# A change to a kernel

A Trainium2 kernel in Tile. Each change is traced through the code before it is run; then its result is given, and at the end why.

## The inputs

The reference program's inputs, by name, type and shape:

~~~text
L0_attn_X: float32 [4, 512, 512]
L0_attn_ln_w: float32 [512]
L0_attn_ln_b: float32 [512]
L0_attn_W_in: float32 [512, 1536]
L0_attn_W_out: float32 [512, 512]
L0_ffn_gate_w: float32 [512, 64]
L0_ffn_bias: float32 [64]
L0_ffn_w_gate: float32 [64, 512, 192]
L0_ffn_w_up: float32 [64, 512, 192]
L0_ffn_w_down: float32 [64, 192, 512]
L0_ffn_ws_gate: float32 [512, 192]
L0_ffn_ws_up: float32 [512, 192]
L0_ffn_ws_down: float32 [192, 512]
~~~

## The kernel

This version passes the check below. Parts that the changes do not touch are left out, as marked.

~~~python
import math
from contextlib import ExitStack
import concourse.bass as bass
import concourse.tile as tile
from concourse import mybir
from concourse.masks import make_identity
from concourse._compat import with_exitstack
F32 = mybir.dt.float32
BF = mybir.dt.bfloat16
U32 = mybir.dt.uint32
I32 = mybir.dt.int32
AF = mybir.ActivationFunctionType
ALU = mybir.AluOpType
AX = mybir.AxisListType
P = 128
B, S, D = 4, 512, 512
T = B * S
NT = T // P
TPB = S // P
DC = D // P
H, DH = 16, 32
HG = P // DH
NC = H // HG
ROT = DH // 2
E, K, F = 64, 6, 192
G, KG = 8, 4
EG = E // G
FH = F // 2
CAP = 96
NEG, BIG = -3.0e38, 3.0e38
EPS = 1e-5
SA, SB = 12, 8
XW = D + E
WS, WX = 2, 3
FT = F // 3
GA = 6
LN2 = math.log(2.0)
W_SCALE = 0.25 * 2.5
class Pieces:
    def __init__(self):
        self.left, self.deferred, self.later = [], [], []
    def add(self, pieces):
        self.left.extend(pieces)
    def take(self):
        if self.left:
            self.left.pop(0)[1]()
    def short(self):
        if self.left and self.left[0][0] < 1.0:
            self.take()
    def long(self, keep=0):
        if sum(p[0] >= 1.0 for p in self.left) > keep:
            self.short()
            self.take()
    def flush(self, n=0):
        todo, self.deferred = self.deferred + self.later[:n], []
        del self.later[:n]
        for go in todo:
            go()
    def all(self):
        while self.left:
            self.take()
            self.flush()
        self.flush(len(self.later))
@with_exitstack
def macaron_kernel(ctx: ExitStack, tc: tile.TileContext, X, ln_w, ln_b, W_in, W_out, gate_w, bias,
                   w_gate, w_up, w_down, ws_gate, ws_up, ws_down, rope, out):
    nc = tc.nc
    X = X.flatten_outer_dims()
    out = out.flatten_outer_dims()
    const = ctx.enter_context(tc.tile_pool(name="const", bufs=1))
    small = ctx.enter_context(tc.tile_pool(name="small", bufs=4))
    xp = ctx.enter_context(tc.tile_pool(name="xp", bufs=1))
    late = ctx.enter_context(tc.tile_pool(name="late", bufs=1))
    wp = ctx.enter_context(tc.tile_pool(name="wp", bufs=WS))
    shelf = xp.tile([P, 9, D], F32, tag="shelf", name="shelf")
    def row_tile(t):
        return shelf[:, t, :] if t < 9 else xp.tile([P, D], F32, tag=f"x{t}", name=f"x{t}")
    dram = ctx.enter_context(tc.tile_pool(name="dram", bufs=1, space=bass.MemoryType.DRAM))
    gw = const.tile([P, DC, E], F32, name="gw")
    nc.scalar.dma_start(gw, gate_w.rearrange("(p c) e -> p c e", c=DC))
    bias_h = const.tile([P, E], F32, name="bias_h")
    nc.scalar.dma_start(bias_h, bias.partition_broadcast(P))
    nc.gpsimd.tensor_scalar(bias_h, bias_h, 0.5, None, ALU.add)
    wsgu = const.tile([P, 2, DC, F], F32, name="wsgu")
    wsd = const.tile([FH, 2, D], F32, name="wsd")
    lnw_b = const.tile([P, D], F32, name="lnw_b")
    lnb_b = const.tile([P, D], F32, name="lnb_b")
    rope_sb = const.tile([P, TPB, 2 * ROT], F32, name="rope_sb")
    ident = const.tile([P, P], F32, name="ident")
    make_identity(nc, ident)
    ones = const.tile([P, P], BF, name="ones")
    nc.gpsimd.memset(ones, 1.0)
    before = const.tile([P, P], BF, name="before")
    nc.gpsimd.affine_select(out=before, in_=ones, compare_op=ALU.is_gt, fill=0.0, base=0,
                            pattern=[[1, P]], channel_multiplier=-1)
    ones8 = const.tile([P, G, G], F32, name="ones8")
    nc.gpsimd.memset(ones8, 1.0)
    lower = const.tile([P, G, G], F32, name="lower")
    nc.gpsimd.affine_select(out=lower, in_=ones8, compare_op=ALU.is_gt, fill=0.0, base=0,
                            pattern=[[1, G], [-1, G]], channel_multiplier=0)
    digit_a = const.tile([P, SA, EG], BF, name="digit_a")
    nc.gpsimd.iota(digit_a, pattern=[[1, SA], [0, EG]], base=1, channel_multiplier=0,
                   allow_small_or_imprecise_dtypes=True)
    digit_b = const.tile([P, SB, EG], BF, name="digit_b")
    nc.gpsimd.iota(digit_b, pattern=[[1, SB], [0, EG]], base=0, channel_multiplier=0,
                   allow_small_or_imprecise_dtypes=True)
    part_1 = const.tile([P, 1], F32, name="part_1")
    nc.gpsimd.iota(part_1, pattern=[[0, 1]], base=1, channel_multiplier=1, allow_small_or_imprecise_dtypes=True)
    part_2 = const.tile([P, 1], F32, name="part_2")
    nc.gpsimd.iota(part_2, pattern=[[0, 1]], base=1 + P, channel_multiplier=1, allow_small_or_imprecise_dtypes=True)
    dump = const.tile([P, 1], F32, name="dump")
    nc.gpsimd.iota(dump, pattern=[[0, 1]], base=T + 1, channel_multiplier=1, allow_small_or_imprecise_dtypes=True)
    same = const.tile([CAP, EG], BF, name="same")
    sel = const.tile([CAP, SB, SA, SB], BF, name="sel")
    pick = const.tile([P, NC, P], F32, name="pick")
    with tc.tile_pool(name="once", bufs=1) as once:
        pick1 = once.tile([P, NC, P], F32, name="pick1")
# ... lines 118 to 123 left out
        eyes = once.tile([CAP, EG, SA], BF, name="eyes")
# ... lines 125 to 128 left out
        band = once.tile([CAP, SA], BF, name="band")
# ... lines 130 to 133 left out
    zero = const.tile([P, XW], F32, name="zero")
    nc.gpsimd.memset(zero, 0.0)
    def row_stats(rows, mv=None):
        mv = small.tile([P, len(rows), 2], F32, tag=f"mv{len(rows)}", name="mv") if mv is None else mv
        for i, r in enumerate(rows):
            st = small.tile([P, 6], F32, tag="st", name="st")
            nc.vector.bn_stats(st, r)
            nc.vector.bn_aggr(mv[:, i, :], st)
        return mv
    def rsqrt(v, n):
        c, rs = (small.tile([P, n], F32, tag=f"{t}{n}", name=t) for t in ("c", "rs"))
        half = small.tile([P, n], I32, tag=f"half{n}", name="half")
        nc.vector.tensor_single_scalar(half, v.bitcast(I32), 1, ALU.arith_shift_right)
        nc.vector.tensor_scalar(rs.bitcast(I32), half, -1.0, float(0x5f3759df), ALU.mult, ALU.add)
        for k in range(3):
            nc.vector.scalar_tensor_tensor(c, rs, -0.5, rs, ALU.mult, ALU.mult)
            nc.vector.tensor_mul(c, c, v)
            nc.vector.scalar_tensor_tensor(rs, c, 1.5, rs, ALU.add, ALU.mult)
            if k == 0:
                yield
        return rs
    def norm_stats(mv, n):
        v = small.tile([P, n], F32, tag=f"v{n}", name="v")
        nc.vector.tensor_scalar(v, mv[:, :, 1], EPS, None, ALU.add)
        return (yield from rsqrt(v, n))
    def both_stats(mv, n):
        v = small.tile([P, 2, n], F32, tag=f"vv{n}", name="vv")
        nc.vector.tensor_scalar(v[:, 0], mv[:, :, 1], EPS, None, ALU.add)
        nc.vector.tensor_scalar(v[:, 1], mv[:, :, 1], 1.0 + EPS, EPS * EPS, ALU.mult, ALU.add)
        return (yield from rsqrt(v.rearrange("p w n -> p (w n)"), 2 * n))
    def transposed(dst, src, n, w, rows, pool, copy):
        ps = pool.tile([P, 512], F32, tag="ps", name="ps_t")
        view = ps[:w, :n * rows].rearrange("p (c r) -> p c r", c=n)
        for c in range(n):
            nc.tensor.transpose(view[:, c, :], src[:, c * w:(c + 1) * w], ident[:rows, :rows])
        return copy(dst, view)
    def gate_up(bT, weights, rows, psum, pool, bufs):
        gu = psum.tile([P, 512], F32, tag="ps", name="gu")
        for c in range(DC):
            nc.tensor.matmul(gu[:rows, :2 * F].rearrange("p (w f) -> p w f", w=2),
                             lhsT=bT[:, c, :], rhs=weights[:, :, c, :], start=c == 0, stop=c == DC - 1)
        sg, h = pool(bufs)
        nc.scalar.activation(sg[:rows], gu[:rows, 0:F], AF.Tanh, scale=0.5)
        def products():
            nc.vector.scalar_tensor_tensor(sg[:rows], sg[:rows], 1.0, gu[:rows, 0:F], ALU.add, ALU.mult)
            nc.vector.tensor_mul(h[:rows], sg[:rows], gu[:rows, F:2 * F])
            return h
        return products
    xn_d = [dram.tile([T + P, XW], F32, tag=f"xn_d{i}", name=f"xn_d{i}") for i in range(2)]
    total = [[dram.tile([T + P, D], F32, tag=f"total{i}{j}", name=f"total{i}{j}") if (i, j) != (1, 0) else out
              for j in range(2)] for i in range(2)]
    def clear(layer, tiles):
        done = [nc.sync.dma_start(total[layer][1][t * P:(t + 1) * P, :], zero[:, :D]).ins for t in tiles]
        if NT in tiles:
            done.append(nc.sync.dma_start(xn_d[layer][T:T + P, :], zero).ins)
            if layer == 0:
                done.append(nc.sync.dma_start(total[layer][0][T:T + P, :], zero[:, :D]).ins)
                done += [nc.sync.dma_start(total[layer][0][t * P:(t + 1) * P, :], zero[:, :D]).ins
                         for t in range(NT - TPB, NT)]
        return done
    SENT = mybir.DependencyInfo(mybir.DependencyClass.Sync, mybir.DependencyReason.DATA)
    loaded = {}
    def load_pair(layer, n, extra):
        at = (n + (0 if layer else WS)) % (WS + WX + layer)
        if at == WS + WX:
            both = xp.tile([P, 9, D], F32, tag="shelf", name="w").rearrange("p k d -> p (k d)")
            gu, dn = both[:, :4 * DC * F], both[:, 4 * DC * F:]
        else:
            pool = extra if at >= WS else wp
            gu = pool.tile([P, 4 * DC * F], F32, tag="wgu", name="w")
            dn = pool.tile([P, 3 * D], F32, tag="wd", name="w")
        wg, wu = gu.rearrange("p (w t c f) -> w p t c f", w=2, t=2, c=DC)
        wd = dn.rearrange("p (k d) -> p k d", k=3)
        two = slice(2 * n, 2 * n + 2)
        loaded[layer, n] = (wg, wu, wd)
        return [lambda: nc.sync.dma_start(wg, w_gate[two].rearrange("t (p c) f -> p t c f", c=DC)),
                lambda: nc.sync.dma_start(wu, w_up[two].rearrange("t (p c) f -> p t c f", c=DC)),
                lambda: nc.sync.dma_start(wd, w_down[two].rearrange("t f d -> (t f) d").rearrange("(p k) d -> p k d", k=3))]
    def load_now(*args):
        for go in load_pair(*args):
            go()
    class Route:
        def __init__(self, layer):
            self.layer = layer
            self.before_g = const.tile([P, E], BF, tag=f"before{layer}", name="before_g")
            nc.vector.memset(self.before_g, 0.0)
            self.acc = const.tile([CAP, G, 2 * SB, EG], BF, tag="acc", name="acc")
            self.en = const.tile([CAP, E], U32, tag="en", name="en")
            self.stats, self.xn, self.xT, self.lgs, self.h, self.hT = {}, {}, {}, {}, {}, {}
            self.M, self.Ms, self.AV, self.late = {}, {}, {}, []
        def use(self, rp, psT, psM, xn_bufs, dig_bufs=1, last=False):
            self.rp, self.psT, self.psM, self.last = rp, psT, psM, last
            self.xn_bufs, self.dig_bufs, self.xp = xn_bufs, dig_bufs, (late, TPB)
        def begin(self, g, xs, tiles=range(TPB)):
            for _ in self.ready(g, row_stats([xs[i] for i in tiles]), tiles):
                pass
        def ready(self, g, mv, tiles=range(TPB)):
            n = len(tiles)
            rs = yield from norm_stats(mv, n)
            off = small.tile([P, n], F32, tag=f"off{n}", name="off")
            self.begun = nc.vector.scalar_tensor_tensor(off, mv[:, :, 0], -1.0, rs, ALU.mult, ALU.mult).ins
            for k, i in enumerate(tiles):
                self.stats[g, i] = rs[:, k:k + 1], off[:, k:k + 1]
        def row(self, g, xs, i):
            t = g * TPB + i
            xn = self.rp.tile([P, D], F32, tag="xn", name="xn", bufs=self.xn_bufs)
            rs, off = self.stats.pop((g, i))
            nc.scalar.activation(xn.rearrange("p (c q) -> p q c", c=DC), xs[i].rearrange("p (q c) -> p q c", c=DC),
                                 AF.Identity, scale=rs, bias=off)
            nc.sync.dma_start(xn_d[self.layer][t * P:(t + 1) * P, 0:D], xn)
            self.xn[g, i] = xn
        def turn(self, g, i):
            xT = self.xp[0].tile([P, DC, P], F32, tag="xT", name="xT", bufs=self.xp[1])
            transposed(xT, self.xn.pop((g, i)), DC, P, P, self.psT, nc.scalar.copy)
            self.xT[g, i] = xT
        def score(self, g, i):
            lg = self.psM.tile([P, 512], F32, tag="ps", name="lg")
            for c in range(DC):
                nc.tensor.matmul(lg[:, :E], lhsT=self.xT[g, i][:, c, :], rhs=gw[:, c, :],
                                 start=c == 0, stop=c == DC - 1)
            if g not in self.lgs:
                self.lgs[g] = self.rp.tile([P, TPB, E], F32, tag="lgs", name="lgs")
            nc.scalar.activation(self.lgs[g][:, i, :], lg[:, :E], AF.Tanh, scale=0.5)
        def choose(self, g):
            for _ in self.choices(g):
                pass
        def choices(self, g):
            rp, tanhs = self.rp, self.lgs[g]
            sb = rp.tile([P, TPB, E], F32, tag="sb", name="sb", bufs=1)
# ... lines 263 to 265 left out
            m1 = rp.tile([P, TPB * G, 4], F32, tag="m1", name="m1", bufs=1)
            m2 = rp.tile([P, TPB * G, 4], F32, tag="m2", name="m2", bufs=1)
            mt = rp.tile([P, TPB * G, 2], F32, tag="mt", name="mt", bufs=1)
# ... lines 269 to 276 left out
            grp = rp.tile([P, TPB, G], F32, tag="grp", name="grp")
# ... lines 278 to 280 left out
            gt = rp.tile([P, TPB, G, G], F32, tag="gt", name="gt", bufs=1)
            eq = rp.tile([P, TPB, G, G], F32, tag="eq", name="eq", bufs=1)
# ... lines 283 to 290 left out
            rank = rp.tile([P, TPB, G], F32, tag="rank", name="rank")
            nc.vector.tensor_reduce(rank, gt, AX.X, ALU.add)
            inn = rp.tile([P, TPB * G], F32, tag="inn", name="inn")
            off = rp.tile([P, TPB * G], F32, tag="off", name="off")
# ... lines 295 to 299 left out
            sx = rp.tile([P, TPB, E + 8 - K], F32, tag="gt", name="sx", bufs=1)
# ... lines 301 to 306 left out
            top = rp.tile([P, TPB, 8], F32, tag="top", name="top")
# ... lines 308 to 310 left out
            sy = rp.tile([P, TPB, E + 8 - K], F32, tag="eq", name="sy", bufs=1)
# ... lines 312 to 314 left out
            M = rp.tile([P, TPB, E], BF, tag="M", name="M", bufs=2 - self.layer)
            nc.vector.tensor_tensor(M, sx[:, :, :E], sy[:, :, :E], ALU.not_equal)
            Ms = rp.tile([P, TPB, E], BF, tag="Ms", name="Ms", bufs=2 - self.layer)
# ... lines 318 to 324 left out
            wt = rp.tile([P, TPB, E], F32, tag="sb", name="wt", bufs=1)
            nc.vector.scalar_tensor_tensor(wt, tanhs, 1.0, M, ALU.add, ALU.mult)
            den = rp.tile([P, TPB], F32, tag="den", name="den")
# ... lines 328 to 332 left out
        def count(self, g):
            rp, M, Ms = self.rp, self.M.pop(g), self.Ms.pop(g)
            pp = self.psM.tile([P, 512], F32, tag="ps", name="pp")
# ... lines 336 to 339 left out
            q = rp.tile([P, TPB, E], I32, tag="eq", name="q", bufs=1)
            nc.vector.tensor_copy(q, ppv)
            nc.vector.tensor_single_scalar(q, q, SB.bit_length() - 1, ALU.arith_shift_right)
            lo = rp.tile([P, TPB, E], BF, tag="lo", name="lo", bufs=1)
            nc.vector.scalar_tensor_tensor(lo, q, -float(SB), ppv, ALU.mult, ALU.add)
            nc.vector.scalar_tensor_tensor(M, ppv, float(CAP), M, ALU.is_lt, ALU.mult)
            hv = rp.tile([P, TPB, E], BF, tag="hv", name="hv", bufs=1)
            nc.vector.scalar_tensor_tensor(hv, q, 1.0, M, ALU.add, ALU.mult)
            self.hv, self.lo = hv, lo
        def digits(self, g, i):
            rp, n = self.rp, 2
            hi, lo = [t[:, i:i + n, :].rearrange("p t (g e) -> p (t g) e", g=G) for t in (self.hv, self.lo)]
            V = rp.tile([P, n * G, 2, SB * EG], BF, tag="V", name="V", bufs=self.dig_bufs)
            nc.vector.tensor_tensor(V[:, :, 1, :].rearrange("p t (b e) -> p t b e", b=SB),
                                    lo.unsqueeze(2).to_broadcast([P, n * G, SB, EG]),
                                    digit_b.unsqueeze(1).to_broadcast([P, n * G, SB, EG]), ALU.is_equal)
            A = rp.tile([P, n * G, SA, EG], BF, tag="A", name="A", bufs=self.dig_bufs)
            nc.vector.tensor_tensor(A, hi.unsqueeze(2).to_broadcast([P, n * G, SA, EG]),
                                    digit_a.unsqueeze(1).to_broadcast([P, n * G, SA, EG]), ALU.is_equal)
            self.AV[g, i] = A, V
        def tokens(self, g, i):
            V = self.AV[g, i][1]
            for j, part in enumerate((part_1, part_2)):
                r = slice(j * G, (j + 1) * G)
                nc.scalar.activation(V[:, r, 0, :], V[:, r, 1, :], AF.Copy, scale=part)
        def spread(self, g, i, psum=None):
            (A, V), n, h = self.AV.pop((g, i)), 2, G // 2
            for k in range(2):
                o = (psum or self.psM).tile([P, 512], F32, tag="ps", name="o")
                ov = o[:CAP].rearrange("p (g w e) -> p g w e", g=h, e=EG)
                for q in range(h):
                    for j in range(n):
                        r = j * G + k * h + q
                        nc.tensor.matmul(ov[:, q].rearrange("p w e -> p (w e)"),
                                         lhsT=A[:, r].rearrange("p a e -> p (a e)"),
                                         rhs=V[:, r].rearrange("p w b -> p (w b)"), start=j == 0, stop=j == n - 1)
                to, pair = self.acc[:, k * h:(k + 1) * h], (g * TPB + i) // n
                index_o, which_o = ov[:, :, :SB], ov[:, :, SB:]
                index, which = to[:, :, :SB], to[:, :, SB:]
                if pair == 0:
                    nc.vector.tensor_copy(index, index_o)
                    nc.vector.memset(which, 0.0)
                else:
                    nc.vector.tensor_tensor(index, index_o, index, ALU.add)
                    nc.vector.scalar_tensor_tensor(which, which_o, float(pair), which, ALU.mult, ALU.add)
        def finish(self, psum=None):
            Z = self.rp.tile([CAP, 2, SB, G, EG], BF, tag="Z", name="Z", bufs=1)
            nc.vector.tensor_tensor(Z.rearrange("p v b g e -> p (v b) g e"), self.acc.rearrange("p g w e -> p w g e"),
                                    same.unsqueeze(1).unsqueeze(1).to_broadcast([CAP, 2 * SB, G, EG]), ALU.mult)
            ps = (psum or self.psM).tile([P, 512], F32, tag="ps", name="slots")
            for b in range(SB):
                nc.tensor.matmul(ps[:CAP, :2 * E].rearrange("p (v e) -> p v e", v=2),
                                 lhsT=sel[:, b].rearrange("p a b -> p (a b)"),
                                 rhs=Z[:, :, b].rearrange("p v g e -> p v (g e)"), start=b == 0, stop=b == SB - 1)
            pt = self.rp.tile([CAP, 2, E], F32, tag="pt", name="pt", bufs=1)
            nc.vector.tensor_copy(pt, ps[:CAP, :2 * E].rearrange("p (v e) -> p v e", v=2))
            none = self.rp.tile([CAP, E], F32, tag="none", name="none", bufs=1)
            nc.vector.tensor_scalar(none, pt[:, 0], 0.0, dump[:CAP], ALU.is_equal, ALU.mult)
            nc.vector.scalar_tensor_tensor(pt[:, 0], pt[:, 1], float(2 * P), pt[:, 0], ALU.mult, ALU.add)
            nc.vector.scalar_tensor_tensor(self.en, pt[:, 0], -1.0, none, ALU.add, ALU.add)
        def gate(self, g, i, bufs=None):
            self.h[g, i] = gate_up(self.xT.pop((g, i)), wsgu, P, self.psM, self.hidden, bufs)
            if bufs is None:
                self.product(g, i)
        def hidden(self, bufs):
            if self.last:
                both = late.tile([P, DC, P], F32, tag="xT", name="sg", bufs=TPB).rearrange("p c q -> p (c q)")
                return both[:, :F], both[:, F:2 * F]
            both = late.tile([P, 2, F], F32, tag="sg", name="sg")
            return both[:, 0, :], both[:, 1, :]
        def product(self, g, i):
            self.h[g, i] = self.h[g, i]()
        def turn_h(self, g, i):
            if self.last:
                hT = late.tile([P, DC, P], F32, tag="xT", name="hT", bufs=TPB)[:FH, 0:2, :]
            else:
                hT = late.tile([FH, 2, P], F32, tag="hT", name="hT")
            transposed(hT, self.h.pop((g, i)), 2, FH, P, self.psT, nc.scalar.copy)
            self.hT[g, i] = hT
        def down(self, g, xs, i, store=True):
            t = g * TPB + i
            so = self.psM.tile([P, 512], F32, tag="ps", name="so")
            hT = self.hT.pop((g, i))
            for c in range(2):
                nc.tensor.matmul(so, lhsT=hT[:, c, :], rhs=wsd[:, c, :], start=c == 0, stop=c == 1)
            nc.vector.scalar_tensor_tensor(xs[i], so, 0.25, xs[i], ALU.mult, ALU.add)
            if store:
                self.late.append((total[self.layer][0][t * P:(t + 1) * P, :], xs[i]))
        def store(self):
            for to, tile_ in self.late:
                nc.sync.dma_start(to, tile_)
            self.late = []
    def experts(layer, en, extra, psA, psB, psD, also):
        with ExitStack() as s:
            ep = s.enter_context(tc.tile_pool(name=f"ep{layer}", bufs=2))
            rows = {}
            def load_rows(e):
                xr = ep.tile([CAP, XW], F32, tag="xr", name="xr", bufs=GA + 5)
                nc.gpsimd.indirect_dma_start(
                    out=xr, out_offset=None, in_=xn_d[layer],
                    in_offset=bass.IndirectOffsetOnAxis(ap=en[:, e:e + 1], axis=0))
                rows[e] = xr
            bTs, hTs = {}, {}
            def turn(e):
                bTs[e] = ep.tile([P, DC, CAP], F32, tag="bT", name="bT", bufs=4)
                transposed(bTs[e], rows[e], DC, P, CAP, psA, nc.vector.tensor_copy)
            def hidden(n):
                wg, wu, _ = loaded[layer, n]
                xa, xb = bTs.pop(2 * n), bTs.pop(2 * n + 1)
                both = []
                for w in (wg, wu):
                    ps = psB.tile([P, 512], F32, tag="ps", name="gu")
                    both.append(ps[:, :3 * CAP])
                    g = both[-1].rearrange("p (k r) -> p k r", k=3)
                    for k in range(3):
                        for c in range(DC):
                            for t, x in enumerate((xa, xb)):
                                nc.tensor.matmul(g[t * FT:(t + 1) * FT, k, :], lhsT=w[:, t, c, k::3], rhs=x[:, c, :],
                                                 start=c == 0, stop=c == DC - 1)
                sg = ep.tile([P, 3 * CAP], F32, tag="sg", name="sg")
                hT = ep.tile([P, 3, CAP], F32, tag="hT", name="hT")
                nc.scalar.activation(sg, both[0], AF.Tanh, scale=0.5)
                nc.vector.scalar_tensor_tensor(sg, sg, 1.0, both[0], ALU.add, ALU.mult)
                nc.vector.tensor_mul(hT.rearrange("p k r -> p (k r)"), sg, both[1])
                hTs[n] = hT
            def down(n):
                wd, hT = loaded.pop((layer, n))[2], hTs.pop(n)
                eos = [psD.tile([P, 512], F32, tag="ps", name="eo") for _ in range(2)]
                for c in range(3):
                    for k in range(2):
                        r = slice(k * FT, (k + 1) * FT)
                        nc.tensor.matmul(eos[k][:CAP], lhsT=hT[r, c, :], rhs=wd[r, c, :], start=c == 0, stop=c == 2)
                for k in range(2):
                    e = 2 * n + k
                    ob = ep.tile([CAP, D], F32, tag="ob", name="ob", bufs=4)
                    nc.scalar.activation(ob, eos[k][:CAP], AF.Copy, scale=rows.pop(e)[:, D + e:D + e + 1])
                    nc.gpsimd.indirect_dma_start(
                        out=total[layer][k], in_=ob, in_offset=None,
                        out_offset=bass.IndirectOffsetOnAxis(ap=en[:, e:e + 1], axis=0),
                        compute_op=ALU.add, **(dict(bounds_check=T - 1, oob_is_err=False) if layer and not k else {}))
            for e in range(GA):
                load_rows(e)
            turn(0)
            turn(1)
            for n in range(E // 2 + 1):
# ... lines 485 to 489 left out
                if n < E // 2:
                    hidden(n)
                    if n + WS + WX + layer < E // 2:
                        *gates, below = load_pair(layer, n + WS + WX + layer, extra)
                        for go in gates:
                            go()
                if n > 0:
                    down(n - 1)
                    for go in lasts:
                        go()
                lasts = [below] if n + WS + WX + layer < E // 2 else []
                also(n)
    ctx.enter_context(tc.manual_schedule(engines={mybir.EngineType.PE}))
    xas = {}
    def load(b, i, op=None):
        rows = slice((b * TPB + i) * P, (b * TPB + i + 1) * P)
        if b < B - 1:
            x = row_tile(b * TPB + i)
            nc.sync.dma_start(x, total[0][0][rows, :])
            xas.setdefault(b, []).append(x)
        x = xas[b][i]
        if b == 0:
            odd = op.tile([P, 2, S], F32, tag="pT", name="odd")[:, 0, :]
            nc.sync.dma_start(odd, total[0][1][rows, :])
            return odd
        for k in range(1 if b < B - 1 else 0, 2):
            nc.gpsimd.dma_start(x, total[0][k][rows, :], accum_op=ALU.add, max_dma_last_dim=D)
    win, chunks = [], []
    def load_win(k):
        if k == 0:
            for _ in range(WS):
                for tag, n in (("wgu", 6), ("wd", 3)):
                    slot = wp.tile([P, n * D], F32, tag=tag, name="w").rearrange("p (c f) -> p c f", c=n)
                    chunks.extend((slot, c) for c in range(n))
        src = (W_out if k == 3 else W_in[:, k * D:(k + 1) * D]).rearrange("(c p) f -> p c f", p=P)
        mine = chunks[k * DC:(k + 1) * DC]
        win.append([slot[:, c, :] for slot, c in mine])
        c = 0
        while c < DC:
            n = sum(other is mine[c][0] for other, _ in mine[c:])
            slot, at = mine[c]
            nc.sync.dma_start(slot[:, at:at + n, :], src[:, c:c + n, :])
            c += n
    with ExitStack() as s:
        extra = s.enter_context(tc.tile_pool(name="wx0", bufs=WX))
        psA = s.enter_context(tc.tile_pool(name="psA", bufs=2, space=bass.MemoryType.PSUM))
        psB = s.enter_context(tc.tile_pool(name="psB", bufs=2, space=bass.MemoryType.PSUM))
        psD = s.enter_context(tc.tile_pool(name="psD", bufs=4, space=bass.MemoryType.PSUM))
        with ExitStack() as f:
            rp = f.enter_context(tc.tile_pool(name="rp0", bufs=2))
            f.enter_context(tc.manual_schedule(engines={mybir.EngineType.SP}))
            xs = []
            for t in range(NT):
# ... lines 543 to 545 left out
                if i == 0:
                    xs.append([])
                xs[g].append(x)
                if t == TPB - 1:
                    nc.sync.dma_start(wsgu[:, 0], ws_gate.rearrange("(p c) f -> p c f", c=DC))
# ... lines 551 to 553 left out
            route.use(rp, psA, psD, 2)
            route.xp = rp, 2 * TPB
            route.begin(0, xs[0])
            for t in range(2 * TPB + 1):
# ... lines 558 to 571 left out
            rest = [go for n in range(WS + WX) for go in load_pair(0, n, extra)]
# ... lines 573 to 576 left out
            def some(n):
                for todo in (rest, more):
                    for _ in range(min(n, len(todo))):
                        todo.pop(0)()
            def spread(g, i):
                route.tokens(g, i)
                route.spread(g, i)
                if i == 0:
                    route.digits(g, 2)
            def count(g):
                route.count(g)
                route.digits(g, 0)
# ... lines 589 to 592 left out
            for g in range(B - 1):
                ahead = g + 2 if g + 2 < B else None
                if ahead:
                    route.row(ahead, xs[ahead], 0)
                if g + 2 == B - 1:
                    route.xp = late, TPB
                for i in range(TPB + 1):
                    if i > 0:
                        route.turn_h(g, i - 1)
                    if i < TPB:
                        route.gate(g, i)
# ... lines 604 to 609 left out
                    if step:
                        step()
                    route.store()
                    some(1)
                    if i > 0:
                        route.down(g, xs[g], i - 1)
            route.finish()
            route.store()
            some(len(more))
        def also(n):
            for k in range(2 * n - E + 6, 2 * n - E + 8):
                if 0 <= k < 3:
                    load_win(k)
        experts(0, route.en, extra, psA, psB, psD, also)
    with ExitStack() as s:
        qp = s.enter_context(tc.tile_pool(name="qp", bufs=2))
        op = s.enter_context(tc.tile_pool(name="op", bufs=4))
        vp = s.enter_context(tc.tile_pool(name="vp", bufs=2))
        ap = s.enter_context(tc.tile_pool(name="ap", bufs=2))
        rp = s.enter_context(tc.tile_pool(name="rp1", bufs=1))
        psS = s.enter_context(tc.tile_pool(name="psS", bufs=3, space=bass.MemoryType.PSUM))
        psT = s.enter_context(tc.tile_pool(name="psT", bufs=2, space=bass.MemoryType.PSUM))
        s.enter_context(tc.manual_schedule(engines={mybir.EngineType.Activation, mybir.EngineType.DVE}))
        route = Route(1)
        route.use(rp, psT, psT, 2)
        class Banks:
            def tile(self, shape, dtype, tag, name):
                return psS.tile([P, 2, S], F32, tag="sc", name=name)[:, 0, :]
        nmq = qp.tile([P, TPB, P], F32, name="nmq", bufs=1)
        nmv = nmq.rearrange("p q (j r) -> p q j r", j=HG)
        xas[B - 1] = xs[B - 1]
        xs, stats, qT, kT, v, nmT, keyed = xas, {}, {}, {}, {}, {}, {}
        work = Pieces()
        def places(b):
            qT[b] = qp.tile([P, DC, S], F32, tag="qT", name="qT")
            kT[b] = qp.tile([P, DC, S], F32, tag="kT", name="kT")
            v[b] = vp.tile([P, TPB, D], F32, tag="v", name="v")
        def first(b, mv, tiles=range(TPB)):
            n = len(tiles)
            rs = yield from both_stats(mv, n)
            off, up = (small.tile([P, n], F32, tag=f"{t}{n}", name=t) for t in ("foff", "up"))
            nc.vector.scalar_tensor_tensor(off, mv[:, :, 0], -1.0, rs[:, 0:n], ALU.mult, ALU.mult)
            nc.vector.tensor_scalar(up, rs[:, 0:n], 1.0, None, ALU.add)
            for k, i in enumerate(tiles):
                stats[b, i] = mv[:, k, 0:1], rs[:, n + k:n + k + 1], off[:, k:k + 1], up[:, k:k + 1]
        def stat_later(b, mv, i):
            work.later.append(lambda: row_stats([xs[b][i]], mv[:, i:i + 1, :]))
        def steps_later(steps):
            work.later.extend([lambda: next(steps, None)] * 2)
        def summed(b):
            mv = small.tile([P, TPB, 2], F32, tag="mv4", name="mv")
            for i in range(TPB):
                stat_later(b, mv, i)
            steps_later(first(b, mv))
        def qkv(b):
            lns, lTs, qks = {}, {}, {}
            def row(i):
# ... lines 667 to 680 left out
                lns[i] = ap.tile([P, D], F32, tag="row", name="ln", bufs=1)
                nc.vector.scalar_tensor_tensor(lns[i], xs[b][i], m, lnw_b, ALU.subtract, ALU.mult)
                nc.vector.scalar_tensor_tensor(lns[i], lns[i], rr, lnb_b, ALU.mult, ALU.add)
            def turn(i):
                lTs[i] = ap.tile([P, DC, P], F32, tag="lT", name="lT")
                transposed(lTs[i], lns.pop(i), DC, P, P, psT, nc.scalar.copy)
            def proj(i, n):
                if n == 0 and i + 1 < TPB:
                    row(i + 1)
                pq = psT.tile([P, 512], F32, tag="ps", name="pq")
# ... lines 691 to 696 left out
                qk = ap.tile([P, H, DH], F32, tag="qk", name="qk")
                rt = ap.tile([P, H, ROT], F32, tag="rt", name="rt")
# ... lines 699 to 701 left out
            def turned(i, qk, rt):
                cosb = rope_sb[:, i, 0:ROT].unsqueeze(1).to_broadcast([P, H, ROT])
                sinb = rope_sb[:, i, ROT:2 * ROT]
                for o in range(2):
                    nc.vector.tensor_tensor(
                        rt[:, :, o:ROT:2], qk[:, :, 1 - o:ROT:2],
                        sinb[:, o:ROT:2].unsqueeze(1).to_broadcast([P, H, ROT // 2]), ALU.mult)
                nc.vector.tensor_tensor(qk[:, :, 0:ROT], qk[:, :, 0:ROT], cosb, ALU.mult)
                nc.vector.tensor_add(qk[:, :, 0:ROT], qk[:, :, 0:ROT], rt)
            def heads(i, n):
                to = (qT, kT)[n][b][:, :, i * P:(i + 1) * P]
                if n == 0:
                    transposed(to, qks.pop((i, n)), DC, P, P, psT, lambda d, f: nc.scalar.activation(
                        d, f, AF.Copy, scale=1.0 / math.sqrt(DH)))
                else:
                    keyed[b] = transposed(to, qks.pop((i, n)), DC, P, P, psT, nc.scalar.copy).ins
                    _, _, off, up = stats[b, i]
                    nc.scalar.activation(xs[b][i], xs[b][i], AF.Identity, scale=up, bias=off)
            pieces = [(0.1, lambda: row(0)), (0.5, lambda: turn(0))]
            for i in range(TPB):
# ... lines 722 to 726 left out
                pieces.append((0.5, lambda i=i: heads(i, 0)))
                pieces.append((0.5, lambda i=i: heads(i, 1)))
            return pieces
        def project(b):
            mv = small.tile([P, TPB, 2], F32, tag="mv4", name="mv")
            def part(q):
                po = psT.tile([P, 512], F32, tag="ps", name="po")
                for c in range(NC):
                    nc.tensor.matmul(po, lhsT=qT[b][:, c, q * P:(q + 1) * P], rhs=win[3][c],
                                     start=c == 0, stop=c == NC - 1)
                nc.vector.tensor_add(xs[b][q], xs[b][q], po)
                if b < B - 1:
                    stat_later(b, mv, q)
                    if q == TPB - 1:
                        steps_later(route.ready(b, mv))
            return [(3.4, lambda q=q: part(q)) for q in range(TPB)]
        def early_rows(b):
            def part(i):
                while (b, i) not in route.stats:
                    work.flush(1)
                route.row(b, xs[b], i)
            return [(0.1, lambda i=i: part(i)) for i in range(2)]
        rest = (1.0, lambda: None)
        def scored(b, chosen):
            def part(i):
                route.score(b, i)
                if i + 2 < TPB:
                    route.row(b, xs[b], i + 2)
                if i == TPB - 1:
                    steps = route.choices(b)
                    chosen.append(lambda: next(steps, None))
                    work.later[:0] = chosen * 7
            pieces = [(0.5, lambda: route.turn(b, 0)), rest]
            for i in range(TPB):
                if i + 1 < TPB:
                    pieces.append((0.5, lambda i=i: route.turn(b, i + 1)))
                pieces.append((1.4, lambda i=i: part(i)))
            return pieces
        def gated(b):
            def part(i):
                route.store()
                if i > 0:
                    route.down(b, xs[b], i - 1)
                route.gate(b, i)
            pieces = []
            for i in range(TPB):
                if i > 0:
                    pieces.append((0.3, lambda i=i: route.turn_h(b, i - 1)))
                pieces.append((4.3, lambda i=i: part(i)))
            return pieces
        def queued(b, chosen):
            def last():
                route.down(b, xs[b], TPB - 1)
                while work.later and work.later[0] in chosen:
                    work.flush(1)
                route.store()
                route.count(b)
            def digits(i):
                if i > 0:
                    route.spread(b, i - 2)
                route.digits(b, i)
            pieces = [(0.3, lambda: route.turn_h(b, TPB - 1)), (1.7, last)]
            for i in (0, 2):
                pieces += [(0.6, lambda i=i: digits(i)), (1.0, lambda i=i: route.tokens(b, i)), rest]
            pieces.append((0.6, lambda: route.spread(b, 2)))
            return pieces
        def sums(b, pieces, keep):
            sm = vp.tile([P, TPB, HG, NC], F32, tag="sm", name="sm", bufs=1)
            def logs(r):
                n = r.stop - r.start
                y, t = (vp.tile([P, TPB, HG, NC], F32, tag=f"log{k}", name=f"log{k}", bufs=1)[:, :, :, 0:n] for k in "yt")
                x, out = sm[:, :, :, r], nmv[:, :, :, r]
                nc.vector.tensor_scalar(y, x.bitcast(I32), LN2 / 2 ** 23, (0.043 - 127.0) * LN2, ALU.mult, ALU.add)
                nc.scalar.activation(t, y, AF.Exp, scale=-1.0)
                yield
                nc.vector.tensor_tensor(t, t, x, ALU.mult)
                nc.vector.scalar_tensor_tensor(y, t, -1.0, y, ALU.add, ALU.add)
                nc.vector.tensor_tensor(out, out, y, ALU.subtract)
                nc.scalar.activation(t, y, AF.Exp, scale=-1.0)
                yield
                nc.vector.tensor_tensor(t, t, x, ALU.mult)
                nc.vector.scalar_tensor_tensor(out, out, 1.0, t, ALU.add, ALU.subtract)
            first = logs(slice(0, NC - 1))
            for c in range(NC):
                for q in range(TPB):
                    if c == NC - 1 and q > 0:
                        next(first, None)
                    if (c, q) == (NC - 1, TPB - 1):
                        rows_of_sums(b, qp, "nmT")
                    scs = [psS.tile([P, 2, S], F32, tag="sc", name="sc") for _ in range(2)]
                    for j in range(HG):
                        rows = slice(j * DH, (j + 1) * DH)
                        nc.tensor.matmul(scs[j // 2][:, j % 2, :], lhsT=qT[b][rows, c, q * P:(q + 1) * P],
                                         rhs=kT[b][rows, c, :], start=True, stop=True)
                    for pair in range(2):
                        nc.vector.tensor_reduce(nmv[:, q, 2 * pair:2 * pair + 2, c], scs[pair], AX.X, ALU.max,
                                                negate=True)
                    pieces.flush(1)
                    pieces.short()
                    for j in range(HG):
                        nc.scalar.activation(scs[j // 2][:, j % 2, :], scs[j // 2][:, j % 2, :], AF.Exp,
                                             bias=nmq[:, q, j * DH + c:j * DH + c + 1],
                                             accum_out=sm[:, q, j, c:c + 1])
                    pieces.long(keep)
            return logs(slice(NC - 1, NC))
        def rows_of_sums(b, pool, tag):
            nmT.setdefault(b, []).append(pool.tile([P, S], F32, tag=tag, name="nmT", bufs=1))
            ps = psT.tile([P, 512], F32, tag="ps", name="ps_m")
            for q in range(TPB):
                nc.tensor.transpose(ps[:, q * P:(q + 1) * P], nmq[:, q, :], ident)
            nc.scalar.copy(nmT[b][-1], ps)
        def context(b, pieces, room, logs):
            cx = {}
            def scores(c, kt):
                scs = [psS.tile([P, 2, S], F32, tag="sc", name="sct") for _ in range(2)]
                for j in range(HG):
                    rows = slice(j * DH, (j + 1) * DH)
                    nc.tensor.matmul(scs[j // 2][:, j % 2, :], lhsT=kT[b][rows, c, kt * P:(kt + 1) * P],
                                     rhs=qT[b][rows, c, :], start=True, stop=False)
                for j in range(HG):
                    rows = slice(j * DH, j * DH + NC)
                    nc.tensor.matmul(scs[j // 2][:, j % 2, :], lhsT=pick[rows, c, :],
                                     rhs=nmT[b][c // (NC - 1)][rows, :], start=False, stop=True)
                return scs
            def exps(scs):
                pTs = [op.tile([P, 2, S], F32, tag="pT", name="pT") for _ in range(2)]
                for pair in range(2):
                    nc.scalar.activation(pTs[pair], scs[pair], AF.Exp)
                return pTs
            def values(c, kt, pTs):
                if kt == 0:
                    if room:
                        cx[c] = psT.tile([P, 512], F32, tag="ps", name="cx")
                    elif c % 2 == 0:
                        both = psS.tile([P, 2, S], F32, tag="sc", name="cx")
                        cx[c], cx[c + 1] = both[:, 0, :], both[:, 1, :]
                for j in range(HG):
                    h = c * HG + j
                    nc.tensor.matmul(cx[c][j * DH:(j + 1) * DH, :], lhsT=v[b][:, kt, h * DH:(h + 1) * DH],
                                     rhs=pTs[j // 2][:, j % 2, :], start=kt == 0, stop=kt == TPB - 1)
                if kt == TPB - 1:
                    nc.vector.tensor_copy(qT[b][:, c, :], cx.pop(c))
            held = None
            for c in range(NC):
                for kt in range(TPB):
                    scs = scores(c, kt)
                    if c == 0 and kt > 0:
                        next(logs, None)
                    if (c, kt) == (1, 0):
                        rows_of_sums(b, ap, "row")
                    pieces.short()
                    pTs = exps(scs)
                    if held is not None:
                        values(*held)
                    pieces.long()
                    pieces.flush(2)
                    held = (c, kt, pTs)
            values(*held)
        pieces, following = qkv(0), qkv(1)
# ... lines 886 to 888 left out
        for i in range(TPB + 1):
# ... lines 890 to 893 left out
            if i > 0:
                route0.turn_h(B - 1, i - 1)
                route0.down(B - 1, xs[B - 1], i - 1, False)
        nc.vector.memset(nmq, 0.0)
        places(0)
        places(1)
        work.add(pieces)
        done = 0
        while work.left:
            work.take()
            done += 1
            if done == len(pieces) // 3:
                summed(1)
            work.flush(1)
        work.add(following)
        for ins in clear(1, range(NT + 1)):
            tc.add_manual_dep(ins, keyed[0].name, SENT, reason="behind the loads of the sums")
        chosen = []
        for b in range(B):
            if b > 0:
                pieces = project(b - 1)
                if b + 1 < B:
                    places(b + 1)
                    following = qkv(b + 1)
                    pieces.insert(3, following.pop(0))
                    work.add(pieces + following[:-5] + early_rows(b - 1) + following[-5:])
                else:
                    work.add(pieces + [rest, rest] + early_rows(b - 1) + scored(b - 1, chosen) + gated(b - 1))
            logs = sums(b, work, 2)
            work.all()
            if b + 2 == B:
                load_now(1, 0, None)
            if b + 1 == B:
                load_now(1, WS + WX, None)
            if b == 0:
                summed(2)
                summed(3)
            elif b < B - 1:
                chosen = []
                work.add(scored(b - 1, chosen) + gated(b - 1) + queued(b - 1, chosen))
            else:
                work.add([rest, rest] + queued(b - 1, chosen))
            context(b, work, b in (0, B - 1), logs)
            work.all()
            chosen = []
        for k, p in enumerate(project(B - 1)):
            p[1]()
            if k > 0:
                route.begin(B - 1, xs[B - 1], (0, 1) if k == 1 else (k,))
        load_now(1, 1, None)
    with ExitStack() as s:
        extra = s.enter_context(tc.tile_pool(name="wx1", bufs=WX))
        for n in range(WS, WS + WX):
            load_now(1, n, extra)
        psA = s.enter_context(tc.tile_pool(name="psA1", bufs=2, space=bass.MemoryType.PSUM))
        psB = s.enter_context(tc.tile_pool(name="psB1", bufs=2, space=bass.MemoryType.PSUM))
        psD = s.enter_context(tc.tile_pool(name="psD1", bufs=4, space=bass.MemoryType.PSUM))
        with ExitStack() as f:
            g = B - 1
            route.use(f.enter_context(tc.tile_pool(name="rp2", bufs=1)), psA, psD, TPB, 2, True)
# ... lines 954 to 968 left out
            route.count(g)
            route.store()
            for i in (0, 2):
                route.digits(g, i)
# ... lines 973 to 977 left out
            for i in range(TPB):
                route.product(g, i)
                route.turn_h(g, i)
                if i > 0:
                    route.down(g, xs[g], i - 1)
            route.down(g, xs[g], TPB - 1)
            route.store()
        experts(1, route.en, extra, psA, psB, psD, lambda n: None)
        for t in range(NT):
            rows = slice(t * P, (t + 1) * P)
            nc.gpsimd.dma_start(out[rows, :], total[1][1][rows, :], accum_op=ALU.add, max_dma_last_dim=D)
_INS = ['L0_attn_X', 'L0_attn_ln_w', 'L0_attn_ln_b', 'L0_attn_W_in', 'L0_attn_W_out', 'L0_ffn_gate_w',
        'L0_ffn_bias', 'L0_ffn_w_gate', 'L0_ffn_w_up', 'L0_ffn_w_down', 'L0_ffn_ws_gate', 'L0_ffn_ws_up',
        'L0_ffn_ws_down']
def _rope_table():
    import numpy as np
    f = np.float32
    inv = f(1.0) / np.power(f(10000.0), np.arange(0, ROT, 2, dtype=f) / f(ROT)).astype(f)
    ang = np.arange(S, dtype=f)[:, None] * inv[None, :]
    cos, sin = np.repeat(np.cos(ang), 2, axis=1), np.repeat(np.sin(ang), 2, axis=1)
    sin[:, 0::2] *= f(-1.0)
    return np.ascontiguousarray(np.concatenate([cos, sin], axis=1).astype(f))
def kernel(**inputs):
    import numpy as _np
# ... lines 1002 to 1009 left out
    for name, a in given.items():
        arrays[f"in_{name}_dram"] = a
        args.append(nc.dram_tensor(f"in_{name}_dram", a.shape, _mybir.dt.from_np(a.dtype), kind="ExternalInput").ap())
    args.append(nc.dram_tensor("out_0_dram", (B, S, D), _mybir.dt.float32, kind="ExternalOutput").ap())
    with _tile.TileContext(nc) as tc:
        macaron_kernel(tc, *args)
    r = _run(nc, [arrays], core_ids=[0])
    return r.results[0]["out_0_dram"]
~~~

## The check

Each version is built for the chip and then run in the instruction-level simulator with its race detector on. The run must end, and the outputs must be finite and agree with the reference within bounds. A version can fail by a data race, a semaphore race, a deadlock, NaN or inf, wrong values, a read of memory that it has not written, or a refusal by the build. The simulator fills memory that was never written with NaN and refuses most reads of bytes that still belong to an earlier tile. Tile gives a tile its slot at its first write; tiles of one tag take their slots in the order in which the code first writes them, while other ready work may be reordered; a deadlock over slots is found when the kernel is built.

## Change 1, to the kernel above

~~~diff
--- before.py
+++ after.py
@@ -72,9 +72,11 @@
     xp = ctx.enter_context(tc.tile_pool(name="xp", bufs=1))
     late = ctx.enter_context(tc.tile_pool(name="late", bufs=1))
     wp = ctx.enter_context(tc.tile_pool(name="wp", bufs=WS))
-    shelf = xp.tile([P, 9, D], F32, tag="shelf", name="shelf")
+    shelves = []
     def row_tile(t):
-        return shelf[:, t, :] if t < 9 else xp.tile([P, D], F32, tag=f"x{t}", name=f"x{t}")
+        if t == 0:
+            shelves.append(xp.tile([P, 9, D], F32, tag="shelf", name="shelf"))
+        return shelves[-1][:, t, :] if t < 9 else xp.tile([P, D], F32, tag=f"x{t}", name=f"x{t}")
     dram = ctx.enter_context(tc.tile_pool(name="dram", bufs=1, space=bass.MemoryType.DRAM))
     gw = const.tile([P, DC, E], F32, name="gw")
     nc.scalar.dma_start(gw, gate_w.rearrange("(p c) e -> p c e", c=DC))
@@ -194,7 +196,7 @@
     SENT = mybir.DependencyInfo(mybir.DependencyClass.Sync, mybir.DependencyReason.DATA)
     loaded = {}
     def load_pair(layer, n, extra):
-        at = (n + (0 if layer else WS)) % (WS + WX + layer)
+        at = (n + (0 if layer else WS)) % (WS + WX + 1)
         if at == WS + WX:
             both = xp.tile([P, 9, D], F32, tag="shelf", name="w").rearrange("p k d -> p (k d)")
             gu, dn = both[:, :4 * DC * F], both[:, 4 * DC * F:]
@@ -489,15 +491,15 @@
                     turn(2 * n + 3)
                 if n < E // 2:
                     hidden(n)
-                    if n + WS + WX + layer < E // 2:
-                        *gates, below = load_pair(layer, n + WS + WX + layer, extra)
+                    if n + WS + WX + 1 < E // 2:
+                        *gates, below = load_pair(layer, n + WS + WX + 1, extra)
                         for go in gates:
                             go()
                 if n > 0:
                     down(n - 1)
                     for go in lasts:
                         go()
-                lasts = [below] if n + WS + WX + layer < E // 2 else []
+                lasts = [below] if n + WS + WX + 1 < E // 2 else []
                 also(n)
     ctx.enter_context(tc.manual_schedule(engines={mybir.EngineType.PE}))
     xas = {}
@@ -569,7 +571,7 @@
                         with tc.issue_after(route.begun):
                             route.begin(later, xs[later])
                     route.choose(0)
-            rest = [go for n in range(WS + WX) for go in load_pair(0, n, extra)]
+            rest = [go for n in (0, 1, 2, 4, 5) for go in load_pair(0, n, extra)]
             more = [lambda t=t: clear(0, (t,)) for t in range(NT + 1)]
             more += [lambda: nc.sync.dma_start(rope_sb, rope.rearrange("(i p) c -> p i c", p=P)),
                      lambda: nc.sync.dma_start(lnw_b, ln_w.partition_broadcast(P)),
@@ -616,6 +618,7 @@
             route.finish()
             route.store()
             some(len(more))
+            load_now(0, 3, extra)
         def also(n):
             for k in range(2 * n - E + 6, 2 * n - E + 8):
                 if 0 <= k < 3:
@@ -762,21 +765,23 @@
                     pieces.append((0.5, lambda i=i: route.turn(b, i + 1)))
                 pieces.append((1.4, lambda i=i: part(i)))
             return pieces
-        def gated(b):
+        def gated(b, tiles=range(TPB)):
             def part(i):
                 route.store()
                 if i > 0:
                     route.down(b, xs[b], i - 1)
                 route.gate(b, i)
+            def last():
+                route.down(b, xs[b], TPB - 1)
+                route.store()
             pieces = []
-            for i in range(TPB):
+            for i in tiles:
                 if i > 0:
                     pieces.append((0.3, lambda i=i: route.turn_h(b, i - 1)))
                 pieces.append((4.3, lambda i=i: part(i)))
-            return pieces
+            return pieces + ([(0.3, lambda: route.turn_h(b, TPB - 1)), (1.7, last)] if TPB - 1 in tiles else [])
         def queued(b, chosen):
             def last():
-                route.down(b, xs[b], TPB - 1)
                 while work.later and work.later[0] in chosen:
                     work.flush(1)
                 route.store()
@@ -785,7 +790,7 @@
                 if i > 0:
                     route.spread(b, i - 2)
                 route.digits(b, i)
-            pieces = [(0.3, lambda: route.turn_h(b, TPB - 1)), (1.7, last)]
+            pieces = [(1.0, last)]
             for i in (0, 2):
                 pieces += [(0.6, lambda i=i: digits(i)), (1.0, lambda i=i: route.tokens(b, i)), rest]
             pieces.append((0.6, lambda: route.spread(b, 2)))
@@ -918,7 +923,7 @@
                     pieces.insert(3, following.pop(0))
                     work.add(pieces + following[:-5] + early_rows(b - 1) + following[-5:])
                 else:
-                    work.add(pieces + [rest, rest] + early_rows(b - 1) + scored(b - 1, chosen) + gated(b - 1))
+                    work.add(pieces + gated(b - 2, (2, 3)) + early_rows(b - 1) + scored(b - 1, chosen) + gated(b - 1))
             logs = sums(b, work, 2)
             work.all()
             if b + 2 == B:
@@ -930,7 +935,7 @@
                 summed(3)
             elif b < B - 1:
                 chosen = []
-                work.add(scored(b - 1, chosen) + gated(b - 1) + queued(b - 1, chosen))
+                work.add(scored(b - 1, chosen) + gated(b - 1, range(TPB if b == 1 else 2)) + queued(b - 1, chosen))
             else:
                 work.add([rest, rest] + queued(b - 1, chosen))
             context(b, work, b in (0, B - 1), logs)
@@ -977,10 +982,11 @@
             route.finish(psB)
             for i in range(TPB):
                 route.product(g, i)
-                route.turn_h(g, i)
+            for i in range(TPB + 1):
+                if i < TPB:
+                    route.turn_h(g, i)
                 if i > 0:
                     route.down(g, xs[g], i - 1)
-            route.down(g, xs[g], TPB - 1)
             route.store()
         experts(1, route.en, extra, psA, psB, psD, lambda n: None)
         for t in range(NT):
~~~

### Trace

1. Diff inventory, in order.
   - `row_tile`: the tag "shelf" tile (xp, bufs=1) is now created at each call with t == 0 and reached as `shelves[-1]`.
   - `load_pair`: modulus is 6 in both layers, so layer 0 also uses the shelf.
   - `experts`: prefetch distance is 6 in both layers.
   - `rest`: pairs 0, 1, 2, 4, 5. `load_now(0, 3, extra)` follows `some(len(more))`.
   - `gated`: takes `tiles` and takes over the last turn_h/down. `queued` loses them.
   - b = 3 sums: `[rest, rest]` becomes `gated(b - 2, (2, 3))`. b = 2 context: gated only for tiles 0, 1.
   - Tail: four products first, then turn_h/down. Tags touched: late "xT", psA "ps", psD "ps".

2. Slots of layer 0. `at = (n + 2) % 6`: n=0,1,2 give 2,3,4 (extra, bufs 3); n=3 gives 5 (shelf); n=4,5 give 0,1 (wp, bufs 2). The list `(0, 1, 2, 4, 5)` is exactly the non-shelf pairs, 15 pieces as before, and the loop calls `some(1)` 3·5 = 15 times. The shelf holds 9·512 = 4608 columns; a pair needs 3072 + 1536 = 4608. No new tag is added, so no space grows.

3. Is pair 3 written over live X rows? Shelf rows are t = 0..8: groups 0 and 1 and xs[2][0]. At g=2, i=1 `route.down(2, xs[2], 0)` writes that row, and `route.store()` at i=2 sends it. `load_now(0, 3, extra)` is traced after the loop and the final store. SP is in program order there, and all older accessors stand earlier, so the new tile's slot wait can be met. The rows kept for layer 1, xs[B-1], are t = 12..15, outside the shelf.

4. Can prefetching a shelf pair deadlock? At n=3, hidden(3) runs, then the gates of pair 9 are traced into a new shelf tile. The old tile is still needed by down(3), traced at n=4, because gate and down weights are one tile here. The DMA on SP therefore waits for PE's down(3). PE needs pair 4 for hidden(4), loaded before experts began, and pair 8's `below`, possibly held behind on SP, is wanted only at iteration 9. A middle trip is the same: pair 15 waits on down(9), with pairs 10 to 14 requested at n=4..8; the last is pair 27, waiting on down(21). The wait chain points backwards only, so no cycle forms. The data write of `below` comes after down(n).

5. Last trips and `load_win`. n + 6 < 32 stops at n=25, loading pair 31. `lasts` uses the same bound as `below`. wp pairs satisfy n % 6 in {4, 5}: the last are 28 and 29. `also(29)` loads k=0,1 from the first wp slot (pair 28, whose down(28) was in iteration 29). `also(30)` loads k=2, reaching the second slot after down(29). Under the old modulus 28 and 29 were also wp's last pairs (30 % 5 = 0, 31 % 5 = 1), so that schedule stays closed.

6. Layer 1's shelf. `load(0, 0)` calls row_tile(0), making a fresh tile behind pair 27, whose down ran at n=28. All later rows with t < 9 take `shelves[-1]`. Were a row with t between 1 and 8 loaded before t=0, it would address the first shelf tile, not the fresh one. The call sites of `load` are left out, so that order is not shown; `load` itself appends rows by i. Each row is written by a DMA before use, and b=0 is the first batch worked on.

7. Is load_now(1, 5) still behind all row uses? It runs after `work.all()` of sums(3). That work now includes `gated(1, (2, 3))`: turn_h(1,1); store, down(1,1), gate(1,2); turn_h(1,2); down(1,2), gate(1,3); turn_h(1,3); last = down(1,3) and store. gated(2) follows in full and ends with down(2,3) and store. Every shelf row is finished and its store issued first. The DMA's completion is a tracked dependence of the tile. This closes.

8. Tiles of late held across the b=2/b=3 boundary. After gated(1, range(2)): sg holds h[1,1] (bufs=1), and xT holds (1,2) and (1,3) (bufs=4). Between them run queued(1), project(2) and score-free pieces: count, digits and spread use rp tiles and psT, never sg or xT. At b=3 turn_h(1,1) reads sg before gate(1,2) rewrites it. scored(2) starts turning only after gate(1,3) has freed every xT. `TPB - 1 in tiles` is false for range(2), true for (2, 3) and the full range. So each down runs exactly once.

9. Does `queued` at b=2 count too soon? `last` drains `while work.later and work.later[0] in chosen`; chosen was inserted at the front by `work.later[:0] = chosen * 7`, and others only append. Choices are thus run through those entries, then store, then count. Bodies of choices and count are partly left out; their relation to one another is not altered.

10. early_rows(2) loops `while (b, i) not in route.stats: work.flush(1)`. project(2) stands first in the list and queues four stats plus two steps of `route.ready`. norm_stats yields once, so two `next` calls finish it. Removing the two `rest` pieces only removes spacing.

11. PSUM in these phases: psS is 3 tiles of two banks, psT two of one, eight in all. In the contexts with `room` (b = 0, 3) cx holds one psT bank. At b=3 queued now lacks down and turn_h, and count and spread take one tile at a time, so it asks for less. In sums(3) the moved pieces take and release one psT tile each, by ACT or DVE readers in the same piece. No tile waits on a later piece.

12. Tail. Old PE order: turn_h0, turn_h1, down0, turn_h2, down1, turn_h3, down2, down3. The new loop gives i=0: turn_h0; i=1: turn_h1, down0; through i=4: down3. It is the same PE order. Products move ahead on DVE, and each only reads its own gu and writes its own sg/h views. The xT tag has 4 slots, held by the four sg tiles; hT0 takes sg0's slot once its transposes have read it. All four gu banks of psD free before `so`. This closes.

13. Weighing. The riskiest new access is layer 0's reuse of the shelf: X rows, then pairs 3..27, then rows again. The position of `load_now(0, 3, extra)` after the last store and `shelves[-1]` after a new tile at t=0 close it, with the unseen load order as the residual. No fault was found; the forecast is a pass.

Verdict before the run: it passes the check (chance of passing: 83 in 100).

### Result

The version passed the check. It also gave the right result on a Trainium2 chip.

## Why change 1 passed

A near version deadlocked:

~~~text
DeadlockException: Deadlock detected!
Tile w_1377 (needed by I-1378, InstDMACopy from kernel.py::209) is waiting for a slot of tag 'shelf' of pool 'xp' (bufs=1); all of that tag's slots are held by shelf_70.
Tile w_1881 (needed by I-1883, InstDMACopy from kernel.py::209) is waiting for a slot of tag 'wgu' of pool 'wp' (bufs=2); all of that tag's slots are held by w_509, w_511.
Tile w_1882 (needed by I-2003, InstDMACopy from kernel.py::211) is waiting for a slot of tag 'wd' of pool 'wp' (bufs=2); all of that tag's slots are held by w_510, w_512.
[cut]
~~~

From that version to this one:

~~~diff
--- before.py
+++ after.py
@@ -73,7 +73,9 @@
     late = ctx.enter_context(tc.tile_pool(name="late", bufs=1))
     wp = ctx.enter_context(tc.tile_pool(name="wp", bufs=WS))
-    shelf = xp.tile([P, 9, D], F32, tag="shelf", name="shelf")
+    shelves = []
     def row_tile(t):
-        return shelf[:, t, :] if t < 9 else xp.tile([P, D], F32, tag=f"x{t}", name=f"x{t}")
+        if t == 0:
+            shelves.append(xp.tile([P, 9, D], F32, tag="shelf", name="shelf"))
+        return shelves[-1][:, t, :] if t < 9 else xp.tile([P, D], F32, tag=f"x{t}", name=f"x{t}")
     dram = ctx.enter_context(tc.tile_pool(name="dram", bufs=1, space=bass.MemoryType.DRAM))
     gw = const.tile([P, DC, E], F32, name="gw")
~~~

The riskiest place is the shelf in layer 0. It holds X rows first, then pairs 3, 9, 15, 21 and 27 (`at == WS + WX`), then the rows that `load` fetches again through `row_tile`. What keeps it right is `if t == 0:` with `shelves.append(...)`: the second use is a new tile, so the first tile's last accessors stand before `load_now(0, 3, extra)`.

The near version kept one `shelf` tile, so `load` still wrote `shelf_70` after layer 0's experts. The message says `w_1377` waits for tag 'shelf', "held by shelf_70". `w_1377` is likely pair 3's one weight tile, which holds its gate, up and down weights; the message does not say so. The cycle, by the code: pair 3 waits for the release of `shelf_70`; that waits for the reloaded rows; they read the sums of `total[0]`, which the experts complete; `hidden(3)` needs pair 3. The waits on 'wgu' and 'wd', held by `w_509` to `w_512`, are likely followers: pairs 4 and 5 are never consumed.

The rule is that a slot frees only after every accessor of its tile, later ones in the code included. The message shows the holding. In the earlier kernel layer 0 used modulus 5, so only layer 1's pairs took the shelf, from `load_now(1, WS + WX, None)` on, after the last row use.

The trace in hindsight. Steps 3 and 6 decide it and hold, with the new tile at `t == 0`, and step 13 names it as the riskiest access. The trace did not spell out the cycle that a single `shelf` tile would give.

Step 11 is false in "take and release one psT tile each": `part(i)` of `gated` for i = 2 and 3 runs `route.down` and `route.gate`, so it takes two, `so` and `gu`. They are read in the same piece, so the closing stands.

Step 6's doubt, whether `load` reaches t = 0 first, rests on call sites left out; the build's success makes it likely settled. Step 9 rests partly on left-out bodies, and step 12 on the left-out gate calls of the tail.

To carry over. When a single-slot tag is lent to other tiles between two uses of a long-lived tile, check that the later use creates a new tile; a handle kept across the loan holds the slot until accesses that depend on the borrower.
